# A change to a kernel

A Trainium2 kernel in raw Bass. Each change is traced through the code before it is run; then its result is given, and at the end why.

## The inputs

From the reference program:

~~~python
kernel_name = 'mk_sandwich_d1_jaxref_r8_5503b9'
~~~

The reference program's inputs, by name, type and shape:

~~~text
L0_attn_inputs: float32 [1, 2048, 512]
L0_attn_conv_w: float32 [3, 512, 384]
L0_attn_conv_b: float32 [384]
L0_attn_wq: float32 [128, 16, 64]
L0_attn_bq: float32 [16, 64]
L0_attn_wk: float32 [128, 16, 64]
L0_attn_bk: float32 [16, 64]
L0_attn_wv: float32 [128, 16, 64]
L0_attn_bv: float32 [16, 64]
L0_attn_wo: float32 [16, 64, 128]
L0_attn_bo: float32 [128]
L0_attn_proj_w: float32 [128, 512]
L0_attn_proj_b: float32 [512]
L0_ffn_W: float32 [512, 512]
L0_ffn_b: float32 [512]
L0_ffn_A: float32 [8, 16, 512]
L0_ffn_B: float32 [8, 512, 16]
L0_ffn_router_W: float32 [8, 512]
L0_ffn_router_b: float32 [8]
~~~

## The kernel

This version passes the check below. Parts that the changes do not touch are left out, as marked.

~~~python
from contextlib import ExitStack
import concourse.bass as bass
from concourse import mybir
F32 = mybir.dt.float32
F32R = mybir.dt.float32r
BF16 = mybir.dt.bfloat16
ALU = mybir.AluOpType
ACT = mybir.ActivationFunctionType
AX_X = mybir.AxisListType.X
P = 128
EPS = 1e-5
MASKED = -1e9
LORA_SCALING = 2.0
Q_START, Q_END = 107, -1
def attention_ffn_sandwich(
    nc: bass.Bass, x: bass.AP, conv_w: bass.AP, conv_b: bass.AP,
    wq: bass.AP, bq: bass.AP, wk: bass.AP, bk: bass.AP, wv: bass.AP, bv: bass.AP,
    wo: bass.AP, bo: bass.AP, proj_w: bass.AP, proj_b: bass.AP,
    ffn_w: bass.AP, ffn_b: bass.AP, lora_a: bass.AP, lora_b: bass.AP,
    router_w: bass.AP, router_b: bass.AP, out: bass.AP,
):
    _, L, D = x.shape
    C, H, E = wq.shape
    TAPS = conv_w.shape[0]
    NE, R = lora_a.shape[:2]
    KT = D // P
    NBLK = L // P
    GB = 4
    GT = GB * P
    NG = NBLK // GB
    NP = H // 2
    NK = TAPS * KT
    NH = NK // 2
    SCALE = float(E) ** -0.5
# ... lines 35 to 39 left out
    with ExitStack() as ctx:
        def sb(name, shape, dt=F32, scope=ctx):
            return scope.enter_context(nc.sbuf_tensor(name, shape, dt))
        def bank(name):
            return ctx.enter_context(nc.psum_tensor(name, [P, 512], F32))
        def sem(name):
            return ctx.enter_context(nc.semaphore(name))
# ... lines 47 to 50 left out
        def norm_set(name):
            return (sb(f"{name}_raw_sb", [P, GB, 6]), sb(f"{name}_mv", [P, GB, 2]), sb(f"{name}_ve", [P, GB]),
                    sb(f"{name}_rs", [P, GB]))
# ... lines 54 to 89 left out
        NB = 3 * NP + 3 + 1
# ... lines 91 to 103 left out
        vh = work[:, 0:8, :].rearrange("p (b u) n -> p b (u n)", u=2)
# ... lines 105 to 112 left out
        S_BANK = [bank("scores0"), bank("scores1")]
        Q_BANK, K_BANK = bank("proj_q"), bank("proj_k")
        T_BANK = [bank("trans0"), bank("trans1")]
        V_BANK = bank("context")
        O_BANK = bank("attn_out")
        CONV_BANK = [Q_BANK, K_BANK, V_BANK]
        VH_BANK = [T_BANK[0], T_BANK[1], V_BANK]
        PJ_BANK = S_BANK
# ... lines 121 to 127 left out
        edge_zero, edge_step, edge_n, edge_full = sem("edge_zero"), sem("edge_step"), sem("edge_n"), sem("edge_full")
        edge_hi_done, edge_split = sem("edge_hi_done"), sem("edge_split")
        edge_var, edge_rstd = sem("edge_var"), sem("edge_rstd")
        ln1_raw, ln1_stats, ln1_var, ln1_rstd = sem("ln1_raw"), sem("ln1_stats"), sem("ln1_var"), sem("ln1_rstd")
        xn_ready, xt_full, xt_hi_done, xt_split = sem("xn_ready"), sem("xt_full"), sem("xt_hi_done"), sem("xt_split")
        halo_done, conv_full, qkv_hi_done, qkv_split = sem("halo_done"), sem("conv_full"), sem("qkv_hi_done"), sem("qkv_split")
        v_full, vh_ready = sem("v_full"), sem("vh_ready")
        q_full, k_full, q_ready, k_ready = sem("q_full"), sem("k_full"), sem("q_ready"), sem("k_ready")
        s_full, nmax_ready, exp_done, rinv_ready = sem("s_full"), sem("nmax_ready"), sem("exp_done"), sem("rinv_ready")
        pn_ready, t_full = sem("pn_ready"), sem("t_full")
        ptA_ready, ptB_ready = sem("ptA_ready"), sem("ptB_ready")
        pv_full, ctx_hi_done, ctx_split, o_used = sem("pv_full"), sem("ctx_hi_done"), sem("ctx_split"), sem("o_used")
        oacc_full, o_hi_done, o_split, pj_full, pj_evac = sem("oacc_full"), sem("o_hi_done"), sem("o_split"), sem("pj_full"), sem("pj_evac")
# ... lines 141 to 170 left out
        NJ = NBLK // 2
        FREE = NJ // 2
        FINISH = [(0, 0, 0, 2), (1, 1, 1, 1), (1, 1, 1, 2), (1, 1, 1, 2)]
        NY = GB
        ON_POOL = NBLK - 2
        def finish(j, place):
            done = sum(sum(f) for f in FINISH[:j - FREE]) + sum(FINISH[j - FREE][:place])
            return range(done, done + FINISH[j - FREE][place])
        def flat(t):
            return t[:, :, :].rearrange("p a n -> p (a n)")
# ... lines 181 to 187 left out
                    (wv.rearrange("c h e -> c (h e)"), ""),
                    (wo.rearrange("(p two) e w -> (two e) p w", two=2), "p t n"), (proj_w, "")]
        NW = len(splits)
        def landing(i):
            return vh[:, i % 4, 0:splits[i][2]]
        CH = [2, 0, 1]
        X_SLOTS = [3, 4, 5, 6]
        QK_AFTER = [1, 5]
        N_SMALL = 6
        N_FFN = KT + 5
        block = ctx.enter_context(nc.Block())
        @block.sync
        def _(sp):
            for b in range(GB):
# ... lines 202 to 216 left out
            for g in range(1, NG):
                sp.dma_start(x1[:, g * GB:(g + 1) * GB, :], xd[g]).then_inc(x_rest, 16)
            sp.wait_ge(conv_full, 3 * NG)
            sp.dma_start(w_raw[:, :, :], ffn_w.rearrange("(t p) d -> p t d", p=P)).then_inc(ffn_in, 16)
            for t in range(KT):
# ... lines 222 to 226 left out
            def store(n):
                sp.dma_start(outd[n], base[:, n, :]).then_inc(out_done, 16)
# ... lines 229 to 235 left out
        def rsqrt_chain(pool, n, stats_sem, var_sem, done_sem, count, mv, ve, rs, half):
            pool.wait_ge(stats_sem, count)
            nc.gpsimd.tensor_tensor(ve, mv, eps_sb[0:ve.shape[0], 0:n], ALU.add).then_inc(var_sem, 1)
            pool.wait_ge(var_sem, count)
            nc.gpsimd.tensor_tensor(rs, ve, half, ALU.pow).then_inc(done_sem, 1)
# ... lines 241 to 266 left out
            def halo(g, at_edge):
                pool.wait_ge(edge_split, 1)
                for dst, src in ((xt_hi, edge_hi), (xt_lo, edge_lo)):
                    nc.gpsimd.tensor_copy(dst[:, :, 0:GT + 2:GT + 1], src[:, :, at_edge]).then_inc(halo_done, 1)
            halo(0, slice(0, 2))
            def x1_sums(g1, before):
                for b in range(GB):
                    pool.wait_ge(on_ready, before + (b + 1))
                    xb = x1[:, bass.ds(4 * g1 + b, 1), :].rearrange("p a d -> p (a d)")
                    nc.gpsimd.tensor_tensor(xb, xb, rows[:, b, :], ALU.add).then_inc(x1_ready, 1)
            def x1_scales(g1, n):
                rsqrt_chain(pool, GB, ln2_stats, ln2_var, ln2_rstd, n, mv_2[:, :, 1], ve_2[:, :],
                            rs_2[:, :], neg_half[:, :])
                pool.wait_ge(ln2_rstd, n)
                nc.gpsimd.tensor_tensor(avg_w[:, bass.ds(4 * g1, 4)], rs_2[:, :], rowmask[:, bass.ds(4 * g1, 4)],
                                        ALU.mult).then_inc(ln2_kept, 1)
                nc.gpsimd.tensor_copy(stats2[:, bass.ds(4 * g1, 4), 0], mv_2[:, :, 0]).then_inc(ln2_kept, 1)
                nc.gpsimd.tensor_copy(stats2[:, bass.ds(4 * g1, 4), 1], rs_2[:, :]).then_inc(ln2_kept, 1)
            def attn_scales(n):
                rsqrt_chain(pool, GB, lno_stats, lno_var, lno_rstd, n, mv_o[:, :, 1], ve_o[:, :],
                            rs_o[:, :], neg_half[:, :])
            def group(g, first, last):
                if not last:
                    pool.wait_ge(conv_full, 3 * g + 3)
                    halo(g + 1, bass.ds(2 * g + 2, 2))
                for p in range(NP):
                    for h in range(2):
                        pool.wait_ge(rinv_ready, 16 * g + (2 * p + h + 1))
                        part = probs[:, p % 2, 4 * h:4 * h + 4, :]
                        nc.gpsimd.tensor_tensor(
                            part, part, rinv[:, p % 2, 4 * h:4 * h + 4].unsqueeze(2).broadcast_to([P, 4, P]),
                            ALU.mult).then_inc(pn_ready, 1)
                    if p == 0 and not first:
                        attn_scales(g)
                    if p == 1 and not last:
                        rsqrt_chain(pool, GB, ln1_stats, ln1_var, ln1_rstd, g + 2, mv_1[:, :, 1], ve_1[:, :],
                                    rs_1[:, :], neg_half[:, :])
                    if p == 1 and not first:
                        x1_sums(g - 1, 4 * g - 4)
                    if p == 3 and not first:
                        x1_scales(g - 1, g)
# ... lines 308 to 323 left out
            def residual(n):
                pool.wait_ge(yn_ready, n + 1)
                nc.gpsimd.tensor_tensor(base[:, n, :], base[:, n, :], x1[:, n, :], ALU.add).then_inc(res_ready, 1)
# ... lines 327 to 335 left out
        def _(act):
# ... lines 337 to 341 left out
            def split_hi(i):
                act.wait_ge(w_in[i % 4], 16 * (i // 4 + 1))
                nc.scalar.activation(splits[i][0], landing(i), ACT.Copy, scale=splits[i][3]).then_inc(w_hi_done, 1)
            def xt_hi_part(n, b, bk):
                act.wait_ge(xt_full, n)
                nc.scalar.activation(xt_hi[:, :, 1 + b * P:1 + (b + 1) * P],
                                     bk[:, :].rearrange("p (k t) -> p k t", k=KT), ACT.Copy).then_inc(xt_hi_done, 1)
# ... lines 349 to 352 left out
            nc.scalar.activation(edge_hi[:, :, :], V_BANK[:, 0:KT * 2 * NG].rearrange("p (k t) -> p k t", k=KT),
                                 ACT.Copy).then_inc(edge_hi_done, 1)
            act.wait_ge(bias_full, 1)
            nc.scalar.activation(biases[:, :], S_BANK[0][:, 0:NB], ACT.Copy).then_inc(bias_done, 1)
            nc.scalar.activation(bq_sc[:, :], S_BANK[0][:, 0:NP], ACT.Copy, scale=SCALE).then_inc(bias_done, 1)
            for i in range(GB, NW):
                split_hi(i)
            act.wait_ge(bias_done, 2)
            def evac_qk(g, p):
                act.wait_ge(q_full, 8 * g + (p + 1))
                nc.scalar.activation(qT[:, p % 2, :], Q_BANK[:, :], ACT.Identity, bias=bq_sc[:, p:p + 1]).then_inc(q_ready, 1)
                act.wait_ge(k_full, 8 * g + (p + 1))
                nc.scalar.activation(kT[:, p % 2, :], K_BANK[:, :], ACT.Identity, bias=bk_sb[:, p:p + 1]).then_inc(k_ready, 1)
            def exps(g, p, h):
                act.wait_ge(nmax_ready, 16 * g + (2 * p + h + 1))
                if p >= 2:
                    act.wait_ge(t_full, 16 * g + (2 * (p - 2) + h + 1))
                for b in range(GB):
                    c = 4 * h + b
                    last = nc.scalar.activation(probs[:, p % 2, c, :], S_BANK[h][:, b * P:(b + 1) * P], ACT.Exp,
                                                bias=nmax[:, p % 2, c:c + 1], accum_out=rsum[:, p % 2, c:c + 1])
                last.then_inc(exp_done, 1)
            def conv_hi(m, n):
                act.wait_ge(conv_full, n)
                nc.scalar.activation(qkv_hi[:, m, :], CONV_BANK[m][:, :], ACT.Identity,
                                     bias=conv_bias[:, CH[m]:CH[m] + 1]).then_inc(qkv_hi_done, 1)
            def context_hi(g, p):
                act.wait_ge(pv_full, 8 * g + (p + 1))
                if p >= 2:
                    act.wait_ge(o_used, (NP - 1) * g + (p - 1))
                nc.scalar.activation(ctx_hi[:, p % 2, :], V_BANK[:, :], ACT.Identity,
                                     bias=bv_sb[:, p:p + 1]).then_inc(ctx_hi_done, 1)
            def wT_hi_part(k):
                act.wait_ge(wT_full, k + 1)
                nc.scalar.activation(wT_hi[:, k, :], BASE_BANK[k % 2][:, :], ACT.Copy).then_inc(wT_hi_done, 1)
            def group(g, last):
                for u in range(2 * GB):
                    act.wait_ge(v_full, 8 * g + (u + 1))
                    nc.scalar.activation(vh[:, u // 2, (u % 2) * 512:(u % 2) * 512 + 512], VH_BANK[u % 3][:, :],
                                         ACT.Copy).then_inc(vh_ready, 1)
                    if u in QK_AFTER:
                        evac_qk(g, QK_AFTER.index(u))
                for p in range(NP):
                    exps(g, p, 0)
                    exps(g, p, 1)
                    if p + 2 < NP:
                        evac_qk(g, p + 2)
                    if p >= 1:
                        context_hi(g, p - 1)
                    if not last and p in X_SLOTS:
                        b = X_SLOTS.index(p)
                        xt_hi_part(4 * g + (GB + b + 1), b, T_BANK[0])
                if not last:
                    conv_hi(0, 3 * g + 4)
                else:
                    wT_hi_part(0)
                    wT_hi_part(1)
                context_hi(g, NP - 1)
                if not last:
                    conv_hi(1, 3 * g + 5)
                else:
                    act.wait_ge(bT_full, 1)
                    nc.scalar.activation(bT[:, :], T_BANK[0][:, :], ACT.Copy).then_inc(bT_ready, 1)
                    act.wait_ge(rT_full, 1)
                    nc.scalar.activation(rT[:, :, :], T_BANK[1][:, 0:KT * NE].rearrange("p (k e) -> p k e", k=KT),
                                         ACT.Copy).then_inc(rT_ready, 1)
                    wT_hi_part(2)
                act.wait_ge(oacc_full, g + 1)
                nc.scalar.activation(o_hi[:, :], O_BANK[:, :], ACT.Identity, bias=bo_sb[:, 0:1]).then_inc(o_hi_done, 1)
                if not last:
                    conv_hi(2, 3 * g + 6)
            for m in range(3):
                conv_hi(m, m + 1)
            with act.Fori(0, NG - 1) as g:
                group(g, False)
            group(NG - 1, True)
            wT_hi_part(3)
            act.wait_ge(aT_full, 1)
            nc.scalar.activation(aT_hi[:, :, :], TT_BANK[:, :].rearrange("p (k c) -> p k c", k=KT), ACT.Copy).then_inc(aT_hi_done, 1)
            def x2_hi(j, b):
                act.wait_ge(x2_full, 2 * j + b + 1)
                nc.scalar.activation(x2T_hi[:, j % 2, :, b * P:(b + 1) * P],
                                     X2_BANK[b][:, :].rearrange("p (k t) -> p k t", k=KT), ACT.Copy).then_inc(x2_hi_done, 1)
            def x2_hi_pair(j):
                if j >= 2:
                    act.wait_ge(tt_full, j - 1)
                x2_hi(j, 0)
                x2_hi(j, 1)
            def tt_hi(j):
                act.wait_ge(tt_full, j + 1)
                nc.scalar.activation(tT_hi[:, 2 * j * P:2 * (j + 1) * P], TT_BANK[:, 0:2 * P], ACT.Copy).then_inc(tt_hi_done, 1)
            def y_norm(n):
                act.wait_ge(y_scaled, n + 1)
                nc.scalar.activation(base[:, n, :], base[:, n, :], ACT.Identity, bias=y_nmr[:, n % NY:n % NY + 1],
                                     scale=rs_o[:, n % NY:n % NY + 1]).then_inc(yn_ready, 1)
            x2_hi_pair(0)
            for j in range(NJ):
# ... lines 450 to 456 left out
                if j == FREE:
# ... lines 458 to 460 left out
                    act.wait_ge(bs_ready, 1)
                    nc.scalar.activation(bS_hi, bT[:, :], ACT.Copy).then_inc(bs_hi_done, 1)
                for place in range(4):
                    if place == 3 and j != FREE - 1:
# ... lines 465 to 470 left out
        def _(dve):
            nc.vector.memset(acc[:, :], 0.0).then_inc(acc_done, 1)
            nc.vector.memset(ones[:, :], 1.0).then_inc(dve_const, 1)
            def raw_waited(raw, count):
                count = count if type(count) is int else dve.to_reg(count)
                dve.wait_ge(dve_const, 1)
                dve.wait_ge(raw, count)
            def x_block(n):
                if type(n) is int:
                    return x1[:, n, :]
                return x1[:, bass.ds(n, 1), :].rearrange("p a d -> p (a d)")
            def aggregate(raw, mv, raw_sem, count, done):
                raw_waited(raw_sem, count)
                for b in range(GB):
                    last = nc.vector.bn_aggr(mv[:, b, :], raw[:, b, :])
                last.then_inc(done, 1)
            def ln1_statistics(gg):
                for b in range(GB):
                    nc.vector.bn_stats(raw_1[:, b, :], x_block(4 * gg + b)).then_inc(ln1_raw, 1)
                aggregate(raw_1, mv_1, ln1_raw, 4 * gg + GB, ln1_stats)
            def normed(gg, b, n_free):
                dve.wait_ge(ln1_rstd, gg + 1)
                if n_free is not None:
                    dve.wait_ge(xt_full, n_free)
                nc.vector.tensor_scalar(xn[:, b % 2, :], x_block(4 * gg + b), mv_1[:, b, 0:1], rs_1[:, b:b + 1],
                                        ALU.subtract, ALU.mult).then_inc(xn_ready, 1)
            def xt_lo_part(n, b, bk):
                dve.wait_ge(xt_hi_done, n)
                nc.vector.tensor_tensor(xt_lo[:, :, 1 + b * P:1 + (b + 1) * P], bk[:, :].rearrange("p (k t) -> p k t", k=KT),
                                        xt_hi[:, :, 1 + b * P:1 + (b + 1) * P].bitcast(F32), ALU.subtract).then_inc(xt_split, 1)
            def split_lo(i):
                dve.wait_ge(w_hi_done, i + 1)
                nc.vector.scalar_tensor_tensor(out=splits[i][1], in0=landing(i), scalar=splits[i][3],
                                               in1=splits[i][0].bitcast(F32), op0=ALU.mult,
                                               op1=ALU.subtract).then_inc(w_split, 1)
# ... lines 506 to 529 left out
            def conv_lo(m, n):
                dve.wait_ge(qkv_hi_done, n)
                nc.vector.scalar_tensor_tensor(
                    out=qkv_lo[:, m, :], in0=CONV_BANK[m][:, :], scalar=conv_bias[:, CH[m]:CH[m] + 1],
                    in1=qkv_hi[:, m, :].bitcast(F32), op0=ALU.add, op1=ALU.subtract).then_inc(qkv_split, 1)
            def row_max(g, p, h):
                dve.wait_ge(s_full, 16 * g + (2 * p + h + 1))
                nc.vector.tensor_reduce(nmax[:, p % 2, 4 * h:4 * h + 4], S_BANK[h][:, :].rearrange("p (a k) -> p a k", a=4),
                                        op=ALU.max, axis=AX_X, negate=True).then_inc(nmax_ready, 1)
            def row_inv(g, p, h):
                dve.wait_ge(exp_done, 16 * g + (2 * p + h + 1))
                nc.vector.reciprocal(rinv[:, p % 2, 4 * h:4 * h + 4], rsum[:, p % 2, 4 * h:4 * h + 4]).then_inc(rinv_ready, 1)
            def probs_back(g, p, h):
                dve.wait_ge(t_full, 16 * g + (2 * p + h + 1))
                nc.vector.tensor_copy(pT[:, 4 * h:4 * h + 4, :], T_BANK[h][:, :].rearrange("p (a k) -> p a k", a=4)
                                      ).then_inc(ptA_ready if h == 0 else ptB_ready, 1)
            def context_lo(g, p):
                dve.wait_ge(ctx_hi_done, 8 * g + (p + 1))
                nc.vector.scalar_tensor_tensor(out=ctx_lo[:, p % 2, :], in0=V_BANK[:, :], scalar=bv_sb[:, p:p + 1],
                                               in1=ctx_hi[:, p % 2, :].bitcast(F32), op0=ALU.add,
                                               op1=ALU.subtract).then_inc(ctx_split, 1)
            def attn_row_statistics(b):
                nc.vector.bn_stats(raw_o[:, b, :], rows[:, b, :]).then_inc(lno_raw, 1)
            def attn_statistics(n):
                for b in range(GB):
                    attn_row_statistics(b)
                aggregate(raw_o, mv_o, lno_raw, 4 * n, lno_stats)
            def attn_norm(n):
                dve.wait_ge(lno_rstd, n)
                for b in range(GB):
                    nc.vector.tensor_scalar(rows[:, b, :], rows[:, b, :], mv_o[:, b, 0:1], rs_o[:, b:b + 1],
                                            ALU.subtract, ALU.mult).then_inc(on_ready, 1)
            def x1_statistics(n, before):
                for b in range(GB):
                    dve.wait_ge(x1_ready, before + (b + 1))
                    nc.vector.bn_stats(raw_2[:, b, :], x_block(before + b)).then_inc(ln2_raw, 1)
                aggregate(raw_2, mv_2, ln2_raw, 4 * n, ln2_stats)
            def x1_averaged(n, before):
                dve.wait_ge(ln2_kept, 3 * n)
                for b in range(GB):
                    dve.wait_ge(acc_done, before + (b + 1))
                    nc.vector.scalar_tensor_tensor(out=acc[:, :], in0=x_block(before + b), scalar=row_weight(before + b),
                                                   in1=acc[:, :], op0=ALU.mult, op1=ALU.add).then_inc(acc_done, 1)
            def row_weight(n):
                if type(n) is int:
                    return avg_w[:, n:n + 1]
                return avg_w[:, bass.ds(n, 1)]
            def wT_lo_part(k):
                dve.wait_ge(wT_hi_done, k + 1)
                nc.vector.tensor_tensor(wT_lo[:, k, :], BASE_BANK[k % 2][:, :], wT_hi[:, k, :].bitcast(F32),
                                        ALU.subtract).then_inc(base_free, 1)
            def group(g, first, last):
                for p in range(NP):
                    if p >= 1:
                        row_inv(g, p - 1, 1)
                    if p >= 2:
                        context_lo(g, p - 2)
                    row_max(g, p, 0)
                    row_max(g, p, 1)
                    if p >= 1:
                        probs_back(g, p - 1, 0)
                        probs_back(g, p - 1, 1)
                    row_inv(g, p, 0)
                    if p == 0 and not first:
                        attn_statistics(g)
                    if p == 1 and not first:
                        attn_norm(g)
                    if p == 1 and not last:
                        ln1_statistics(g + 1)
                    if p == 3 and not first:
                        x1_statistics(g, 4 * g - 4)
                    if p == 4 and not first:
                        x1_averaged(g, 4 * g - 4)
                    if not last and p + 1 in X_SLOTS:
                        b = X_SLOTS.index(p + 1)
                        normed(g + 1, b, 4 * g + (b + 3))
                    if not last and p in X_SLOTS:
                        b = X_SLOTS.index(p)
                        xt_lo_part(4 * g + (GB + b + 1), b, T_BANK[0])
                if last:
                    x2_norm(0)
                    x2_norm(1)
                row_inv(g, NP - 1, 1)
                context_lo(g, NP - 2)
                if not last:
                    conv_lo(0, 3 * g + 4)
                else:
                    wT_lo_part(0)
                probs_back(g, NP - 1, 0)
                probs_back(g, NP - 1, 1)
                if last:
                    wT_lo_part(1)
                context_lo(g, NP - 1)
                if not last:
                    conv_lo(1, 3 * g + 5)
                else:
                    wT_lo_part(2)
                dve.wait_ge(o_hi_done, g + 1)
                nc.vector.scalar_tensor_tensor(out=o_lo[:, :], in0=O_BANK[:, :], scalar=bo_sb[:, 0:1],
                                               in1=o_hi[:, :].bitcast(F32), op0=ALU.add, op1=ALU.subtract).then_inc(o_split, 1)
                if not last:
                    conv_lo(2, 3 * g + 6)
                if last:
                    wT_lo_part(3)
                    x2_lo(0, 0)
                    x2_lo(0, 1)
                    x2_norm(2)
                    x2_norm(3)
                    dve.wait_ge(aT_hi_done, 1)
                    nc.vector.tensor_tensor(aT_lo[:, :, :], TT_BANK[:, :].rearrange("p (k c) -> p k c", k=KT),
# ... lines 640 to 646 left out
            def x2_lo(j, b):
                dve.wait_ge(x2_hi_done, 2 * j + b + 1)
                nc.vector.tensor_tensor(x2T_lo[:, j % 2, :, b * P:(b + 1) * P], X2_BANK[b][:, :].rearrange("p (k t) -> p k t", k=KT),
                                        x2T_hi[:, j % 2, :, b * P:(b + 1) * P].bitcast(F32), ALU.subtract).then_inc(x2_split, 1)
            def x2_norm(n):
                dve.wait_ge(ln2_kept, 3 * (n // GB + 1))
                if n >= 2:
                    dve.wait_ge(x2_full, n - 1)
                nc.vector.tensor_scalar(x2n[:, n % 2, :], x1[:, n, :], stats2[:, n, 0:1], stats2[:, n, 1:2],
                                        ALU.subtract, ALU.mult).then_inc(x2_ready, 1)
# ... lines 657 to 663 left out
            def base_out(n):
                dve.wait_ge(base_full, n + 1)
                nc.vector.tensor_tensor(base[:, n, :], BASE_BANK[n % 2][:, :], y_bias[:, :], ALU.add).then_inc(base_free, 1)
            def tt_lo(j):
                dve.wait_ge(tt_hi_done, j + 1)
                t = slice(2 * j * P, 2 * (j + 1) * P)
                nc.vector.tensor_tensor(tT_lo[:, t], TT_BANK[:, 0:2 * P], tT_hi[:, t].bitcast(F32), ALU.subtract).then_inc(tt_split, 1)
            def y_sum(n):
                dve.wait_ge(y_full, n + 1)
                nc.vector.tensor_tensor(base[:, n, :], Y_BANK[n % 2][:, :], base[:, n, :], ALU.add).then_inc(y_ready, 1)
            def y_statistics(n):
                dve.wait_ge(y_ready, n + 1)
                nc.vector.bn_stats(raw_o[:, n % NY, :], base[:, n, :]).then_inc(y_raw, 1)
            def y_aggregate(n):
                raw_waited(y_raw, n + 1)
                nc.vector.bn_aggr(mv_o[:, n % NY, :], raw_o[:, n % NY, :]).then_inc(y_stats, 1)
            def y_scale(n):
                s = n % NY
                dve.wait_ge(y_rstd, n + 1)
                nc.vector.scalar_tensor_tensor(out=y_nmr[:, s:s + 1], in0=mv_o[:, s, 0:1], scalar=-1.0, in1=rs_o[:, s:s + 1],
                                               op0=ALU.mult, op1=ALU.mult).then_inc(y_scaled, 1)
            def router_sum():
                dve.wait_ge(avg_step, 1)
                nc.vector.tensor_reduce(avg_ms[:, :], avg_m[:, :], op=ALU.add, axis=AX_X).then_inc(avg_step, 1)
                dve.wait_ge(avg_step, 2)
                dve.wait_ge(acc_done, NBLK + 1)
                nc.vector.tensor_scalar(acc[:, :], acc[:, :], avg_ms[:, 0:1], None, ALU.subtract).then_inc(avg_step, 1)
# ... lines 691 to 746 left out
        def _(pe):
            def three(bank_ap, lhs_hi, lhs_lo, rhs_hi, rhs_lo, start, stop):
                nc.tensor.matmul(bank_ap, lhs_hi, rhs_hi, start=start, stop=False)
                nc.tensor.matmul(bank_ap, lhs_hi, rhs_lo, start=False, stop=False)
                return nc.tensor.matmul(bank_ap, lhs_lo, rhs_hi, start=False, stop=stop)
            def x_transposes(bk, b):
                for k in range(KT):
                    last = nc.tensor.transpose(bk[:, k * P:(k + 1) * P], xn[:, b % 2, k * P:(k + 1) * P], ident[:, :])
                last.then_inc(xt_full, 1)
            pe.wait_ge(pool_const, 4)
            for b in range(GB):
                pe.wait_ge(xn_ready, b + 1)
                if b >= 2:
                    pe.wait_ge(xt_split, b - 1)
                x_transposes(T_BANK[b % 2], b)
            pe.wait_ge(edge_step, 2)
# ... lines 763 to 767 left out
            nc.tensor.transpose(S_BANK[0][:, 0:NB], bias_rows[:, :], ident[0:NB, 0:NB]).then_inc(bias_full, 1)
            pe.wait_ge(bias_done, 2)
            pe.wait_ge(w_split, NH)
            pe.wait_ge(edge_split, 1)
            pe.wait_ge(dve_const, 1)
            pe.wait_ge(pool_const, 10)
            def convolve(m, gg, before):
                if m == 0:
                    pe.wait_ge(xt_split, 4 * gg + GB)
                    pe.wait_ge(halo_done, 2 * gg + 2)
                if before is not None:
                    pe.wait_ge((q_ready, k_ready, ctx_split)[m], 8 * before)
                for k in range(NK):
                    c = slice(CH[m] * P, (CH[m] + 1) * P)
                    t = slice(k // KT, k // KT + GT)
                    done = three(CONV_BANK[m][:, :], cw_hi[:, k, c], cw_lo[:, k, c], xt_hi[:, k % KT, t],
                                 xt_lo[:, k % KT, t], k == 0, k == NK - 1)
                done.then_inc(conv_full, 1)
            def project_qk(g, p):
                if p == 0:
                    pe.wait_ge(qkv_split, 3 * g + 3)
                else:
                    pe.wait_ge(q_ready, 8 * g + p)
                    pe.wait_ge(k_ready, 8 * g + p)
                c = slice(p * P, (p + 1) * P)
                three(Q_BANK[:, :], wq_hi[:, c], wq_lo[:, c], qkv_hi[:, 1, :], qkv_lo[:, 1, :], True, True).then_inc(q_full, 1)
                three(K_BANK[:, :], wk_hi[:, c], wk_lo[:, c], qkv_hi[:, 2, :], qkv_lo[:, 2, :], True, True).then_inc(k_full, 1)
            def scores(g, p, first):
                pe.wait_ge(q_ready, 8 * g + (p + 1))
                pe.wait_ge(k_ready, 8 * g + (p + 1))
                if p > 0:
                    pe.wait_ge(exp_done, 16 * g + 2 * p)
                elif not first:
                    pe.wait_ge(pj_evac, 4 * g)
                for h in range(2):
                    nc.tensor.matmul(S_BANK[h][:, :], ident16[:, :], mask16[:, :], start=True, stop=False)
                for b in range(GB):
                    t = slice(b * P, (b + 1) * P)
                    for h in range(2):
                        r = slice(E * h, E * h + E)
                        done = nc.tensor.matmul(S_BANK[h][:, t], qT[r, p % 2, t], kT[r, p % 2, t],
                                                start=False, stop=b == GB - 1)
                        if b == GB - 1:
                            done.then_inc(s_full, 1)
            def transpose_probs(g, p):
                for h in range(2):
                    pe.wait_ge(pn_ready, 16 * g + (2 * p + h + 1))
                    if h == 0 and p > 0:
                        pe.wait_ge(ptA_ready, 8 * g + p)
                    if h == 1 and p > 0:
                        pe.wait_ge(ptB_ready, 8 * g + p)
                    for j in range(4):
                        last = nc.tensor.transpose(T_BANK[h][:, j * P:(j + 1) * P], probs[:, p % 2, 4 * h + j, :], ident[:, :])
                    last.then_inc(t_full, 1)
            def context(g, p):
                if p > 0:
                    pe.wait_ge(ctx_split, 8 * g + p)
                pe.wait_ge(ptA_ready, 8 * g + (p + 1))
                pe.wait_ge(ptB_ready, 8 * g + (p + 1))
                for b in range(GB):
                    for h in range(2):
                        last = nc.tensor.matmul(V_BANK[E * h:E * h + E, b * P:(b + 1) * P],
                                                vh[:, b, (2 * p + h) * E:(2 * p + h + 1) * E],
                                                pT[:, 4 * h + b, :], start=True, stop=True)
                last.then_inc(pv_full, 1)
            def project_out(g, p, first):
                pe.wait_ge(ctx_split, 8 * g + (p + 1))
                if p == 0 and not first:
                    pe.wait_ge(o_split, g)
                last = three(O_BANK[:, :], wo_hi[:, p, :], wo_lo[:, p, :], ctx_hi[:, p % 2, :], ctx_lo[:, p % 2, :],
                             p == 0, p == NP - 1)
                last.then_inc(o_used if p < NP - 1 else oacc_full, 1)
            def values(g, u, first):
                if u == 0:
                    pe.wait_ge(qkv_split, 3 * g + 3)
                    if not first:
                        pe.wait_ge(ptA_ready, 8 * g)
                        pe.wait_ge(ptB_ready, 8 * g)
                if u >= 3:
                    pe.wait_ge(vh_ready, 8 * g + (u - 2))
                t = slice((u // 2) * P, (u // 2 + 1) * P)
                c = slice((u % 2) * 512, (u % 2) * 512 + 512)
                three(VH_BANK[u % 3][:, :], qkv_hi[:, 0, t], qkv_lo[:, 0, t], wv_hi[:, c], wv_lo[:, c],
                      True, True).then_inc(v_full, 1)
            def w_transposes(k):
                if k >= 2:
                    pe.wait_ge(base_free, k - 1)
                else:
                    pe.wait_ge((q_ready, k_ready)[k], 8 * NG)
                for t in range(KT):
                    done = nc.tensor.transpose(BASE_BANK[k % 2][:, t * P:(t + 1) * P], w_raw[:, t, k * P:(k + 1) * P], ident[:, :])
                done.then_inc(wT_full, 1)
            def x2_transposes(j):
                for b in range(2):
                    pe.wait_ge(x2_ready, 2 * j + (b + 1))
                    for k in range(KT):
                        last = nc.tensor.transpose(X2_BANK[b][:, k * P:(k + 1) * P], x2n[:, b, k * P:(k + 1) * P], ident[:, :])
                    last.then_inc(x2_full, 1)
            def lora_b_and_router_transposes():
                for t in range(KT):
                    done = nc.tensor.transpose(T_BANK[0][:, t * P:(t + 1) * P], b_raw[:, t, :, :].rearrange("p e r -> p (e r)"), ident[:, :])
                done.then_inc(bT_full, 1)
                for k in range(KT):
                    done = nc.tensor.transpose(T_BANK[1][:, k * NE:(k + 1) * NE], r_raw[:, k * P:(k + 1) * P], ident[0:NE, 0:NE])
                done.then_inc(rT_full, 1)
            def group(g, first, last):
                for u in range(2 * GB):
                    values(g, u, first)
                    if u in QK_AFTER:
                        project_qk(g, QK_AFTER.index(u))
                for p in range(NP):
                    scores(g, p, first)
                    if p == 1:
                        pe.wait_ge(vh_ready, 8 * g + 8)
                    if not last and p - 1 in X_SLOTS:
                        pe.wait_ge(xt_split, 4 * g + (GB + X_SLOTS.index(p - 1) + 1))
                    if p >= 1:
                        transpose_probs(g, p - 1)
                    if p + 2 < NP:
                        project_qk(g, p + 2)
                    if p >= 1:
                        context(g, p - 1)
                    if p >= 2:
                        project_out(g, p - 2, first)
                    if not last and p in X_SLOTS:
                        b = X_SLOTS.index(p)
                        pe.wait_ge(xn_ready, 4 * g + (GB + b + 1))
                        x_transposes(T_BANK[0], b)
                if not last:
                    convolve(0, g + 1, g + 1)
                else:
                    pe.wait_ge(ffn_in, 16 * N_FFN)
                    w_transposes(0)
                    w_transposes(1)
                transpose_probs(g, NP - 1)
                project_out(g, NP - 2, first)
                context(g, NP - 1)
                if not last:
                    convolve(1, g + 1, g + 1)
                else:
                    lora_b_and_router_transposes()
                    w_transposes(2)
                    w_transposes(3)
                project_out(g, NP - 1, first)
                if not last:
                    convolve(2, g + 1, g + 1)
                else:
                    for k in range(KT):
                        done = nc.tensor.transpose(TT_BANK[:, k * P:(k + 1) * P], a_raw[:, k * P:(k + 1) * P], ident[:, :])
                    done.then_inc(aT_full, 1)
                    pe.wait_ge(bT_ready, 1)
                    pe.wait_ge(rT_ready, 1)
                    x2_transposes(0)
                pe.wait_ge(exp_done, 16 * g + 16)
                pe.wait_ge(o_split, g + 1)
                for b in range(GB):
                    if b >= 2:
                        pe.wait_ge(pj_evac, 4 * g + (b - 1))
                    t = slice(b * P, (b + 1) * P)
                    three(PJ_BANK[b % 2][:, :], o_hi[:, t], o_lo[:, t], pj_hi[:, :], pj_lo[:, :], True, True).then_inc(pj_full, 1)
# ... lines 928 to 934 left out
            def base_product(j, s, b):
                pe.wait_ge(base_free, 2 * j + (b + 3))
                for k in range(KT):
                    t = slice(b * P, (b + 1) * P)
                    last = three(BASE_BANK[b][:, :], x2T_hi[:, s, k, t], x2T_lo[:, s, k, t], wT_hi[:, k, :], wT_lo[:, k, :],
                                 k == 0, k == KT - 1)
                last.then_inc(base_full, 1)
            def tt_product(j, s):
                pe.wait_ge(tt_split, 1 * j + 1)
                for k in range(KT):
                    last = three(TT_BANK[:, 0:2 * P], aT_hi[:, k, :], aT_lo[:, k, :], x2T_hi[:, s, k, :], x2T_lo[:, s, k, :],
                                 k == 0, k == KT - 1)
                last.then_inc(tt_full, 1)
            def lora_product(n):
                if n == 0:
                    pe.wait_ge(bs_split, 1)
                else:
                    pe.wait_ge(tt_split, n // 2 + 2)
                if n >= 2:
                    pe.wait_ge(y_ready, n - 1)
                t = slice(n * P, (n + 1) * P)
                three(Y_BANK[n % 2][:, :], tT_hi[:, t], tT_lo[:, t], bS_hi, bS_lo, True, True).then_inc(y_full, 1)
# ... lines 957 to 986 left out
_INS = ['L0_attn_inputs', 'L0_attn_conv_w', 'L0_attn_conv_b', 'L0_attn_wq', 'L0_attn_bq', 'L0_attn_wk', 'L0_attn_bk',
        'L0_attn_wv', 'L0_attn_bv', 'L0_attn_wo', 'L0_attn_bo', 'L0_attn_proj_w', 'L0_attn_proj_b', 'L0_ffn_W',
        'L0_ffn_b', 'L0_ffn_A', 'L0_ffn_B', 'L0_ffn_router_W', 'L0_ffn_router_b']
_OUTS = [((1, 2048, 512), 'float32')]
def kernel(**inputs):
# ... lines 992 to 997 left out
    for name in _INS:
        a = _np.ascontiguousarray(inputs[name])
        arrays[f"in_{name}_dram"] = a
        args.append(nc.dram_tensor(f"in_{name}_dram", a.shape, _mybir.dt.from_np(a.dtype), kind="ExternalInput").ap())
    for i, (shape, dtype) in enumerate(_OUTS):
        dt = _mybir.dt.from_np(_np.dtype(dtype))
        args.append(nc.dram_tensor(f"out_{i}_dram", shape, dt, kind="ExternalOutput").ap())
# ... lines 1005 to 1008 left out
~~~

## The check

Each version is built for the chip and then run in the instruction-level simulator with its race detector on. The run must end, and the outputs must be finite and agree with the reference within bounds. A version can fail by a data race, a semaphore race, a deadlock, NaN or inf, wrong values, a read of memory that it has not written, or a refusal by the build. The simulator fills memory that was never written with NaN and refuses most reads of bytes that still belong to an earlier tile.

## Change 1, to the kernel above

~~~diff
--- before.py
+++ after.py
@@ -131,7 +131,7 @@
         ln1_raw, ln1_stats, ln1_var, ln1_rstd = sem("ln1_raw"), sem("ln1_stats"), sem("ln1_var"), sem("ln1_rstd")
         xn_ready, xt_full, xt_hi_done, xt_split = sem("xn_ready"), sem("xt_full"), sem("xt_hi_done"), sem("xt_split")
         halo_done, conv_full, qkv_hi_done, qkv_split = sem("halo_done"), sem("conv_full"), sem("qkv_hi_done"), sem("qkv_split")
-        v_full, vh_ready = sem("v_full"), sem("vh_ready")
+        v_full, vh_act, vh_dve = sem("v_full"), sem("vh_act"), sem("vh_dve")
         q_full, k_full, q_ready, k_ready = sem("q_full"), sem("k_full"), sem("q_ready"), sem("k_ready")
         s_full, nmax_ready, exp_done, rinv_ready = sem("s_full"), sem("nmax_ready"), sem("exp_done"), sem("rinv_ready")
         pn_ready, t_full = sem("pn_ready"), sem("t_full")
@@ -191,8 +191,11 @@
         def landing(i):
             return vh[:, i % 4, 0:splits[i][2]]
         CH = [2, 0, 1]
-        X_SLOTS = [3, 4, 5, 6]
-        QK_AFTER = [1, 5]
+        X_SLOTS = [2, 4, 6, 6]
+        X_BANK = [T_BANK[0], T_BANK[0], Q_BANK, K_BANK]
+        QK_AFTER = [0, 2]
+        S_AFTER = 3
+        CONV_PARTS = [range(0, 4), range(4, 8), range(8, 12)]
         N_SMALL = 6
         N_FFN = KT + 5
         block = ctx.enter_context(nc.Block())
@@ -387,26 +390,30 @@
                 nc.scalar.activation(wT_hi[:, k, :], BASE_BANK[k % 2][:, :], ACT.Copy).then_inc(wT_hi_done, 1)
             def group(g, last):
                 for u in range(2 * GB):
-                    act.wait_ge(v_full, 8 * g + (u + 1))
-                    nc.scalar.activation(vh[:, u // 2, (u % 2) * 512:(u % 2) * 512 + 512], VH_BANK[u % 3][:, :],
-                                         ACT.Copy).then_inc(vh_ready, 1)
+                    if u == S_AFTER + 2:
+                        exps(g, 0, 0)
+                        exps(g, 0, 1)
+                    if u % 2 == 0:
+                        act.wait_ge(v_full, 8 * g + (u + 1))
+                        nc.scalar.activation(vh[:, u // 2, 0:512], VH_BANK[u % 3][:, :], ACT.Copy).then_inc(vh_act, 1)
                     if u in QK_AFTER:
                         evac_qk(g, QK_AFTER.index(u))
                 for p in range(NP):
-                    exps(g, p, 0)
-                    exps(g, p, 1)
+                    if p > 0:
+                        exps(g, p, 0)
+                        exps(g, p, 1)
                     if p + 2 < NP:
                         evac_qk(g, p + 2)
                     if p >= 1:
                         context_hi(g, p - 1)
-                    if not last and p in X_SLOTS:
-                        b = X_SLOTS.index(p)
-                        xt_hi_part(4 * g + (GB + b + 1), b, T_BANK[0])
+                    for b in range(GB):
+                        if not last and X_SLOTS[b] == p:
+                            xt_hi_part(4 * g + (GB + b + 1), b, X_BANK[b])
                 if not last:
                     conv_hi(0, 3 * g + 4)
                 else:
-                    wT_hi_part(0)
-                    wT_hi_part(1)
+                    for k in range(KT):
+                        wT_hi_part(k)
                 context_hi(g, NP - 1)
                 if not last:
                     conv_hi(1, 3 * g + 5)
@@ -416,7 +423,6 @@
                     act.wait_ge(rT_full, 1)
                     nc.scalar.activation(rT[:, :, :], T_BANK[1][:, 0:KT * NE].rearrange("p (k e) -> p k e", k=KT),
                                          ACT.Copy).then_inc(rT_ready, 1)
-                    wT_hi_part(2)
                 act.wait_ge(oacc_full, g + 1)
                 nc.scalar.activation(o_hi[:, :], O_BANK[:, :], ACT.Identity, bias=bo_sb[:, 0:1]).then_inc(o_hi_done, 1)
                 if not last:
@@ -426,7 +432,6 @@
             with act.Fori(0, NG - 1) as g:
                 group(g, False)
             group(NG - 1, True)
-            wT_hi_part(3)
             act.wait_ge(aT_full, 1)
             nc.scalar.activation(aT_hi[:, :, :], TT_BANK[:, :].rearrange("p (k c) -> p k c", k=KT), ACT.Copy).then_inc(aT_hi_done, 1)
             def x2_hi(j, b):
@@ -536,6 +541,9 @@
                 dve.wait_ge(s_full, 16 * g + (2 * p + h + 1))
                 nc.vector.tensor_reduce(nmax[:, p % 2, 4 * h:4 * h + 4], S_BANK[h][:, :].rearrange("p (a k) -> p a k", a=4),
                                         op=ALU.max, axis=AX_X, negate=True).then_inc(nmax_ready, 1)
+            def values_out(g, u):
+                dve.wait_ge(v_full, 8 * g + (u + 1))
+                nc.vector.tensor_copy(vh[:, u // 2, 512:1024], VH_BANK[u % 3][:, :]).then_inc(vh_dve, 1)
             def row_inv(g, p, h):
                 dve.wait_ge(exp_done, 16 * g + (2 * p + h + 1))
                 nc.vector.reciprocal(rinv[:, p % 2, 4 * h:4 * h + 4], rsum[:, p % 2, 4 * h:4 * h + 4]).then_inc(rinv_ready, 1)
@@ -584,8 +592,14 @@
                         row_inv(g, p - 1, 1)
                     if p >= 2:
                         context_lo(g, p - 2)
+                    if p == 0:
+                        values_out(g, 1)
+                        values_out(g, 3)
                     row_max(g, p, 0)
                     row_max(g, p, 1)
+                    if p == 0:
+                        values_out(g, 5)
+                        values_out(g, 7)
                     if p >= 1:
                         probs_back(g, p - 1, 0)
                         probs_back(g, p - 1, 1)
@@ -600,37 +614,33 @@
                         x1_statistics(g, 4 * g - 4)
                     if p == 4 and not first:
                         x1_averaged(g, 4 * g - 4)
-                    if not last and p + 1 in X_SLOTS:
-                        b = X_SLOTS.index(p + 1)
-                        normed(g + 1, b, 4 * g + (b + 3))
-                    if not last and p in X_SLOTS:
-                        b = X_SLOTS.index(p)
-                        xt_lo_part(4 * g + (GB + b + 1), b, T_BANK[0])
+                    for b in range(GB):
+                        if not last and X_SLOTS[b] == p + 1:
+                            normed(g + 1, b, 4 * g + (b + 3))
+                    for b in range(GB):
+                        if not last and X_SLOTS[b] == p:
+                            xt_lo_part(4 * g + (GB + b + 1), b, X_BANK[b])
                 if last:
                     x2_norm(0)
                     x2_norm(1)
                 row_inv(g, NP - 1, 1)
                 context_lo(g, NP - 2)
+                probs_back(g, NP - 1, 0)
+                probs_back(g, NP - 1, 1)
                 if not last:
                     conv_lo(0, 3 * g + 4)
                 else:
-                    wT_lo_part(0)
-                probs_back(g, NP - 1, 0)
-                probs_back(g, NP - 1, 1)
-                if last:
-                    wT_lo_part(1)
+                    for k in range(KT):
+                        wT_lo_part(k)
                 context_lo(g, NP - 1)
                 if not last:
                     conv_lo(1, 3 * g + 5)
-                else:
-                    wT_lo_part(2)
                 dve.wait_ge(o_hi_done, g + 1)
                 nc.vector.scalar_tensor_tensor(out=o_lo[:, :], in0=O_BANK[:, :], scalar=bo_sb[:, 0:1],
                                                in1=o_hi[:, :].bitcast(F32), op0=ALU.add, op1=ALU.subtract).then_inc(o_split, 1)
                 if not last:
                     conv_lo(2, 3 * g + 6)
                 if last:
-                    wT_lo_part(3)
                     x2_lo(0, 0)
                     x2_lo(0, 1)
                     x2_norm(2)
@@ -771,18 +781,19 @@
             pe.wait_ge(edge_split, 1)
             pe.wait_ge(dve_const, 1)
             pe.wait_ge(pool_const, 10)
-            def convolve(m, gg, before):
-                if m == 0:
+            def convolve(m, gg, before, part=range(NK)):
+                if m == 0 and part[0] == 0:
                     pe.wait_ge(xt_split, 4 * gg + GB)
                     pe.wait_ge(halo_done, 2 * gg + 2)
-                if before is not None:
+                if before is not None and part[0] == 0:
                     pe.wait_ge((q_ready, k_ready, ctx_split)[m], 8 * before)
-                for k in range(NK):
+                for k in part:
                     c = slice(CH[m] * P, (CH[m] + 1) * P)
                     t = slice(k // KT, k // KT + GT)
                     done = three(CONV_BANK[m][:, :], cw_hi[:, k, c], cw_lo[:, k, c], xt_hi[:, k % KT, t],
                                  xt_lo[:, k % KT, t], k == 0, k == NK - 1)
-                done.then_inc(conv_full, 1)
+                if part[-1] == NK - 1:
+                    done.then_inc(conv_full, 1)
             def project_qk(g, p):
                 if p == 0:
                     pe.wait_ge(qkv_split, 3 * g + 3)
@@ -844,11 +855,18 @@
                         pe.wait_ge(ptA_ready, 8 * g)
                         pe.wait_ge(ptB_ready, 8 * g)
                 if u >= 3:
-                    pe.wait_ge(vh_ready, 8 * g + (u - 2))
+                    pe.wait_ge(vh_dve if u % 2 == 0 else vh_act, 4 * g + ((u - 3) // 2 + 1))
                 t = slice((u // 2) * P, (u // 2 + 1) * P)
                 c = slice((u % 2) * 512, (u % 2) * 512 + 512)
                 three(VH_BANK[u % 3][:, :], qkv_hi[:, 0, t], qkv_lo[:, 0, t], wv_hi[:, c], wv_lo[:, c],
                       True, True).then_inc(v_full, 1)
+            def x_block_transposes(g, p):
+                for b in range(GB):
+                    if X_SLOTS[b] == p:
+                        pe.wait_ge(xn_ready, 4 * g + (GB + b + 1))
+                        if b >= 2:
+                            pe.wait_ge((q_ready, k_ready)[b - 2], 8 * g + 8)
+                        x_transposes(X_BANK[b], b)
             def w_transposes(k):
                 if k >= 2:
                     pe.wait_ge(base_free, k - 1)
@@ -875,39 +893,49 @@
                     values(g, u, first)
                     if u in QK_AFTER:
                         project_qk(g, QK_AFTER.index(u))
-                for p in range(NP):
+                    if u == S_AFTER:
+                        scores(g, 0, first)
+                project_qk(g, 2)
+                for p in range(1, NP):
                     scores(g, p, first)
                     if p == 1:
-                        pe.wait_ge(vh_ready, 8 * g + 8)
-                    if not last and p - 1 in X_SLOTS:
-                        pe.wait_ge(xt_split, 4 * g + (GB + X_SLOTS.index(p - 1) + 1))
-                    if p >= 1:
-                        transpose_probs(g, p - 1)
+                        pe.wait_ge(vh_act, 4 * g + 4)
+                        pe.wait_ge(vh_dve, 4 * g + 4)
+                    for b in range(GB):
+                        if not last and X_SLOTS[b] == p - 1 and X_BANK[b] is T_BANK[0]:
+                            pe.wait_ge(xt_split, 4 * g + (GB + b + 1))
+                    if p < NP - 2 and p >= 2:
+                        project_out(g, p - 2, first)
+                    transpose_probs(g, p - 1)
+                    if p >= NP - 2:
+                        project_out(g, p - 2, first)
                     if p + 2 < NP:
                         project_qk(g, p + 2)
-                    if p >= 1:
-                        context(g, p - 1)
-                    if p >= 2:
-                        project_out(g, p - 2, first)
-                    if not last and p in X_SLOTS:
-                        b = X_SLOTS.index(p)
-                        pe.wait_ge(xn_ready, 4 * g + (GB + b + 1))
-                        x_transposes(T_BANK[0], b)
+                    if not last and p == NP - 2:
+                        x_block_transposes(g, p)
+                    if not last and p == NP - 1:
+                        convolve(0, g + 1, g + 1, CONV_PARTS[0])
+                    context(g, p - 1)
+                    if not last and p < NP - 2:
+                        x_block_transposes(g, p)
                 if not last:
-                    convolve(0, g + 1, g + 1)
+                    convolve(0, g + 1, g + 1, CONV_PARTS[1])
                 else:
                     pe.wait_ge(ffn_in, 16 * N_FFN)
                     w_transposes(0)
                     w_transposes(1)
                 transpose_probs(g, NP - 1)
+                if not last:
+                    convolve(0, g + 1, g + 1, CONV_PARTS[2])
                 project_out(g, NP - 2, first)
+                if last:
+                    w_transposes(2)
+                    w_transposes(3)
                 context(g, NP - 1)
                 if not last:
                     convolve(1, g + 1, g + 1)
                 else:
                     lora_b_and_router_transposes()
-                    w_transposes(2)
-                    w_transposes(3)
                 project_out(g, NP - 1, first)
                 if not last:
                     convolve(2, g + 1, g + 1)
~~~

### Trace

1. The hunks in order.
   - Semaphores: `vh_ready` becomes `vh_act` and `vh_dve`.
   - Constants: `X_SLOTS = [2, 4, 6, 6]`. `X_BANK` puts blocks 2 and 3 in Q_BANK and K_BANK. `QK_AFTER = [0, 2]`, and `S_AFTER` and `CONV_PARTS` are new.
   - ScalarE group: only even `u` is copied to vh, `exps(g, 0, *)` comes before u = 5, the x blocks read `X_BANK[b]`, and all `wT_hi_part` calls are gathered.
   - VectorE: new `values_out` for odd `u`. In `group`, it is called around `row_max(g, 0, *)`, `normed` and `xt_lo_part` follow the new slots, `probs_back(g, NP-1, *)` comes before `conv_lo(0)`, and `wT_lo_part` is gathered.
   - TensorE: `convolve` takes parts, `values` waits on the split semaphores, and there is a new `x_block_transposes`. `scores(g, 0)` is issued after u = 3, and projections, context and w transposes are reordered.
   - GpSimd: no hunk touches its `group`.

2. Sizes. The output is 2048 by 512, so KT = 4, NBLK = 16 and NG = 4. The counts `8 * g` for q_ready fix NP = 8, and `CONV_PARTS` ending at 12 fits NK = 12 if TAPS = 3.

3. Do the value copies keep their order? On TensorE, u = 3 reuses the bank of u = 0 and waits `vh_act` ≥ 4g+1, the u = 0 copy. u = 4 reuses u = 1's bank and waits `vh_dve` ≥ 4g+1. u = 5 reuses u = 2's and waits `vh_act` ≥ 4g+2. u = 6 reuses u = 3's and waits `vh_dve` ≥ 4g+2. u = 7 reuses u = 4's and waits `vh_act` ≥ 4g+3. Each semaphore has one incrementing engine and reaches 4g+4, which p = 1 waits for before using the T banks. The formula `4 * g + ((u - 3) // 2 + 1)` matches all five.

4. Is `values_out` legal? A VectorE copy reads one PSUM tensor and writes SBUF, which that engine may do. Its destination columns 512:1024 are the ones `c` selects for odd u. vh was landing space for weights, read by ScalarE's `split_hi` and VectorE's own `split_lo`. The latter waits `w_hi_done`, so ScalarE's reads are over before VectorE moves on. Nothing is wrong here on the printed lines.

5. Does the head of group 0 advance? TensorE issues u = 0, project_qk(0), u = 1, u = 2, then project_qk(1), whose q_ready ≥ 1 comes from `evac_qk(g, 0)` after ScalarE's u = 0. Then come u = 3 and scores(g, 0), with q_ready ≥ 1. VectorE does values_out 1 and 3, then row_max(0, 0) and row_max(0, 1), then values_out 5 and 7. ScalarE does u = 4, then exps(0, 0) and exps(0, 1), needing nmax_ready 1 and 2, then u = 6. TensorE's u = 5 needs only the u = 2 copy. u = 7 needs the u = 4 copy, which precedes the exps. No cycle appears. VectorE then reaches row_inv(0, 0), making rinv_ready = 1. `pj_evac` does not matter for g = 0, since `first` skips it (its later producer is left out).

6. Does the new `normed` place still have its statistics? The condition is `X_SLOTS[b] == p + 1`. With X_SLOTS[0] = 2, block 0 is now normalised in VectorE's p = 1 trip, where the old value 3 put it in the p = 2 trip. Its first line is `dve.wait_ge(ln1_rstd, gg + 1)` with gg = g + 1, so for g = 0 it waits for ln1_rstd ≥ 2.

7. Who raises ln1_rstd to 2? GpSimd's `group` does, with `rsqrt_chain(pool, GB, ln1_stats, ln1_var, ln1_rstd, g + 2, ...)` under `if p == 1 and not last`. This stands after the h loop of the same p. That loop waits `rinv_ready` ≥ `16 * g + (2 * p + h + 1)`: 3 for h = 0 and 4 for h = 1.

8. Who raises rinv_ready to 4? By hand on VectorE for g = 0:
   - p = 0: `row_inv(g, 0, 0)` makes it 1.
   - p = 1: `row_inv(g, 0, 1)` makes it 2. Then come row_max(1, 0), row_max(1, 1), probs_back(0, 0) and probs_back(0, 1), and `row_inv(g, 1, 0)` makes it 3. Then `ln1_statistics(1)` makes ln1_stats 2, and `normed(1, 0, 3)` waits ln1_rstd ≥ 2.
   - p = 2: `row_inv(g, 1, 1)` would make it 4.

   The increment to 4 therefore stands after the wait in the same in-order queue.

9. Is that a closed cycle? GpSimd in its p = 1 trip scales h = 0 at rinv_ready 3, then waits for 4. VectorE waits for ln1_rstd 2, which only GpSimd's chain after that wait gives. Could an earlier increment already have left ln1_rstd at 2? The set-up lines of GpSimd are left out, but block 0 of group 0 needs count 1, and the chain in the group is numbered g + 2 with its own increment of 1, so the value before it is 1. With 2 already present, the chain's count scheme of the passing kernel would be off by one and would not protect `rs_1`. The chain for group 1 also needs ln1_stats ≥ 2, which VectorE gives only in this p = 1 trip, so no set-up chain can supply it. The old order had `row_inv(g, 1, 1)` at the head of p = 2, before normed at the end of p = 2, so GpSimd was released first. The cycle is closed.

10. Could another engine break it? rinv_ready has only `row_inv` as producer, on VectorE. TensorE reaches scores(2), which needs exp_done ≥ 4. ScalarE gives that, since nmax_ready is 4. TensorE then waits in `transpose_probs(g, 1)` for pn_ready 4, which GpSimd withholds. Every engine ends up waiting.

11. The remaining places, briefly. The counts for xt_full stay in block order 0, 1, 2, 3, as slots 2, 4, 6, 6 are visited ascending. `normed` for block 3 at p = 5 waits xt_full ≥ 4g+6, the block 1 transposes of p = 4, which TensorE has issued without needing block 3. Blocks 2 and 3 write Q_BANK and K_BANK after q_ready and k_ready ≥ 8g+8, so the projections there are read out. `convolve` in three parts keeps start at k = 0 and stop at k = 11, with one increment. Its first part, at p = 7, waits xt_split 4(g+1)+4 and so covers Q_BANK's reader. In the last group, w_transposes(2) and (3) need base_free 1 and 2 from `wT_lo_part`, which VectorE reaches after probs_back(7); TensorE's transpose_probs(7) precedes them. None of these is reached before step 8.

12. Weighing. The halt of step 9 holds on every schedule in group 0. Nothing before it showed a race or an illegal operand. The forecast is a deadlock in group 0: VectorE at ln1_rstd ≥ 2, GpSimd at rinv_ready ≥ 4.

Verdict before the run: it deadlocks (chance of passing: 3 in 100).

### Result

The version deadlocked.

~~~text
DeadlockException: Deadlock detected!
simulate(): machine quiescent with 23 timeline(s) still parked — deadlock:
  core 0 I-1226: parked on SemWait { wait: SyncWait { sync_type: semaphore, id: 127, ant_name: Some("ln1_rstd"), wait_mode: sem_ge_imm, wait_value: Some(2), wait_reg: None }, receive_overhead_ns: 11 }
  core 0 I-169: parked on SemWait { wait: SyncWait { sync_type: semaphore, id: 146, ant_name: Some("rinv_ready"), wait_mode: sem_ge_imm, wait_value: Some(4), wait_reg: None }, receive_overhead_ns: 35 }
  core 0 I-2518: parked on SemWait { wait: SyncWait { sync_type: semaphore, id: 153, ant_name: Some("ctx_split"), wait_mode: sem_ge_imm, wait_value: Some(1), wait_reg: None }, receive_overhead_ns: 29 }
[cut]
~~~

## Trying a fix

Steps 6 to 9 found it. The message's I-1226 is `normed(g + 1, 0, ...)` waiting for `ln1_rstd` 2, and I-169 is GpSimd's h = 1 wait for `rinv_ready` 4. The third printed wait, `ctx_split` 1, is `project_out(g, 0)`, held because VectorE never reaches `context_lo(g, 0)`; the rest is cut.

~~~diff
--- before.py
+++ after.py
@@ -300,9 +300,9 @@
                             part, part, rinv[:, p % 2, 4 * h:4 * h + 4].unsqueeze(2).broadcast_to([P, 4, P]),
                             ALU.mult).then_inc(pn_ready, 1)
+                        if p == 1 and h == 0 and not last:
+                            rsqrt_chain(pool, GB, ln1_stats, ln1_var, ln1_rstd, g + 2, mv_1[:, :, 1], ve_1[:, :],
+                                        rs_1[:, :], neg_half[:, :])
                     if p == 0 and not first:
                         attn_scales(g)
-                    if p == 1 and not last:
-                        rsqrt_chain(pool, GB, ln1_stats, ln1_var, ln1_rstd, g + 2, mv_1[:, :, 1], ve_1[:, :],
-                                    rs_1[:, :], neg_half[:, :])
                     if p == 1 and not first:
                         x1_sums(g - 1, 4 * g - 4)
~~~

GpSimd now runs the chain after the h = 0 scaling, which needs only `rinv_ready` 3. VectorE gives that and `ln1_stats` before `normed`, so `ln1_rstd` reaches 2 and `row_inv(g, 1, 1)` follows. In later groups `attn_norm` needs only the p = 0 chain, so no new cycle appears. All counts stay. The remaining risk is a fault hidden behind this halt, such as storage shared with `wT_hi` in the left-out lines, now written earlier; the printed orders hold. Chance of passing: 86 in 100.

The patched version passed the check.

The run confirms that the halt is gone with `X_SLOTS[0] = 2` kept; the patched version was not run on a chip. The patch cures the fault. It gives up GpSimd's freedom to scale the second half of p = 1 before the chain. Block 0's `normed` could instead stand after `row_inv(g, p - 1, 1)` in VectorE's p = 2 trip. The storage risk in the forecast was a guess at left-out lines.

## Why change 1 failed

The rule, visible in the code, is that a wait must not stand ahead, in one in-order queue, of an increment that its own producer needs first. Before the change, `X_SLOTS[0] = 3` protected these lines: `normed` stood in VectorE's p = 2 trip, behind the `row_inv` that opens it. A chip would hang too: the Trainium skill's page "Debugging Trainium Hangs" names an unsatisfiable set of semaphore waits as a cause, and this set follows from program order alone.

The trace in hindsight. The verdict was right. Steps 6 to 9 decided it and hold.

Step 10 is false where it says TensorE "then waits in `transpose_probs(g, 1)` for pn_ready 4". In the p = 2 trip `project_out(g, 0, first)` comes before `transpose_probs(g, 1)`, so TensorE parks on `ctx_split` 1.

Step 9 touched left-out GpSimd set-up lines, but its argument that `ln1_stats` 2 comes only in this trip rests on the printed call of `ln1_statistics(g + 1)`. The pass of the patched version agrees with steps 3, 4, 5 and 11, which found no further halt or illegal operand.

To carry over. When a change moves a wait earlier or an increment later in one engine's queue, list what the awaited engine itself waits for before its increment, follow those waits back through the other engines, and check that every increment among them that comes from the waiting engine stands ahead of the wait in its queue.
